# A change to a kernel

A Trainium2 kernel in raw Bass. Each change is traced through the code before it is run; then its result is given, and at the end why.

## The inputs

From the reference program:

~~~python
kernel_name = 'mk_conv_seq_d2_conv_nchw64_fa0c7b'
~~~

The reference program's inputs, by name, type and shape:

~~~text
x: float32 [8, 64, 256, 256]
L0_conv_qkv_w: float32 [64, 192]
L0_conv_qkv_b: float32 [192]
L0_conv_proj_w: float32 [64, 64]
L0_conv_proj_b: float32 [64]
L0_conv_rpb_table: float32 [225, 4]
L0_conv_norm1_g: float32 [64]
L0_conv_norm1_b: float32 [64]
L0_conv_norm2_g: float32 [64]
L0_conv_norm2_b: float32 [64]
L0_conv_ffn_w1: float32 [64, 256]
L0_conv_ffn_b1: float32 [256]
L0_conv_ffn_w2: float32 [256, 64]
L0_conv_ffn_w2_b: float32 [64]
L0_conv_dw_w: float32 [64, 1, 3, 3]
L0_conv_dw_b: float32 [64]
L1_conv_conv_w: float32 [72, 64]
L1_conv_bn_gamma: float32 [72]
L1_conv_bn_beta: float32 [72]
L1_conv_bn_mean: float32 [72]
L1_conv_bn_var: float32 [72]
L1_conv_lamb_l: float32 [64]
L1_conv_lamb_h: float32 [64]
L1_conv_inside_all: float32 [64, 1, 1]
~~~

## The kernel

This version passes the check below. Parts that the changes do not touch are left out, as marked.

~~~python
from contextlib import ExitStack
import concourse.bass as bass
from concourse import mybir
F32 = mybir.dt.float32
BF16 = mybir.dt.bfloat16
F16 = mybir.dt.float16
ALU = mybir.AluOpType
ACT = mybir.ActivationFunctionType
AX = mybir.AxisListType
C = 64
WS = 8
NH = 4
HD = C // NH
HID = 256
IMG = 256
B = 8
PAIRS = B // 2
TILES = IMG // WS
TOK = WS * IMG
NW = IMG // WS
BANK = 512
NCH = TOK // BANK
ROUNDS = NW // 2
LN_EPS = 1e-5
BN_EPS = 1e-5
G = 8
K2 = 9
YROWS = 10 + IMG
Y0 = 9
HC = HID // 128
FLUSH_STEPS = 3 + 2 + 7 + 2 + 2 + 3 + 3
TAPS = [t for t in range(K2) if t != K2 // 2]
PE_TAPS = TAPS[:4]
DVE_TAPS = TAPS[4:]
HALF = WS // 2
CONV_STEPS = 8 + 1 + 8
def halves():
    return ((0, slice(0, 64)), (1, slice(64, 128)))
def bass_window_block(nc, a, out):
    with ExitStack() as ctx:
        def sb(name, shape, dt=F32):
            return ctx.enter_context(nc.sbuf_tensor(name, shape, dt))
        def sem(name):
            return ctx.enter_context(nc.semaphore(name))
        ident = sb("ident", [128, 128])
        ident_bf = sb("ident_bf", [128, 128], BF16)
        centre = sb("centre", [128, 128])
        mean_of = sb("mean_of", [128, 2])
        headmask = sb("headmask", [128, NH])
        gsel = sb("gsel", [G * K2, C])
        kmask = sb("kmask", [G * K2, K2])
        mean_all = sb("mean_all", [128, 128])
        pick_row = sb("pick_row", [96, 16, 128], BF16)
        pick_max = sb("pick_max", [128, NCH, 2, 8, 128], BF16)
        w_u = sb("w_u", [128, NH, 128])
        b_u = sb("b_u", [128, NH])
        w_v = sb("w_v", [128, C])
        w_p = sb("w_p", [128, 2, 2, 128])
        b_p = sb("b_p", [128, 1])
        w_1 = sb("w_1", [128, HID])
        b_1 = sb("b_1", [128, HC])
        w_2 = sb("w_2", [128, HC, C])
        b_y = sb("b_y", [128, 1])
        taps0 = sb("taps0", [128, K2])
        bias_t = sb("bias_t", [128, NH, 64])
        bias_s = sb("bias_s", [128, NH, 64], F16)
        twice = sb("twice", [128, 128], F16)
# ... lines 68 to 80 left out
        lf_k = sb("lf_k", [G * K2, 2, K2])
        taps1 = sb("taps1", [128, K2])
        l1c = sb("l1c", [128, 8])
        const1 = sb("const1", [128, 1])
        half_neg = sb("half_neg", [128, 32])
        x_in = sb("x_in", [128, TOK])
        xb = sb("xb", [128, TOK])
        sq = sb("sq", [128, TOK])
        z1 = sb("z1", [128, NW, 64])
        z_bd = sb("z_bd", [128, NW, 128])
        u = sb("u", [128, NW, NH, 64])
        v = sb("v", [128, NW, 2, 2, 33])
        var = sb("var", [128, 32])
        rstd = sb("rstd", [128, 32])
        rstd3 = sb("rstd3", [128, 96], BF16)
        rstd_t = sb("rstd_t", [96, 128], BF16)
        zero32 = sb("zero32", [128, 32])
        mx = sb("mx", [128, 128], BF16)
        mx_t = sb("mx_t", [128, 128], BF16)
        rsum = sb("rsum", [128, 2, 8])
        o_n = sb("o_n", [128, 2, 128])
        o_t = sb("o_t", [128, 4, 128])
        x1 = sb("x1", [128, WS + 2, IMG + 2])
        z2 = sb("z2", [128, TOK])
        hid = sb("hid", [128, 2, 4, BANK])
        prob = hid[:, 0, :, :]
        f = sb("f", [128, WS + 1, IMG])
        acc = sb("acc", [128, 2])
        tot = sb("tot", [128, 1])
        mean2 = sb("mean2", [128, 2])
        flags = sb("flags", [128, 2])
        y_in = sb("y_in", [128, WS + 2, IMG + 2])
        res = sb("res", [128, WS, IMG])
        y_end = u[:, :, :, :].rearrange("p a b c -> p (a b c)")[:, 0:2 * 10 * 258].rearrange(
            "p (n r w) -> p n r w", n=2, r=10)
        res_end = hid[:, :, :, :].rearrange("p n j t -> p n (j t)").rearrange("p n (r w) -> p n r w", w=IMG)
        diag = sq[:, 0:len(PE_TAPS) * 128].rearrange("p (m c) -> p m c", c=128)
        ps = ctx.enter_context(nc.psum_tensor("ps", [128, 8, BANK], F32))
        stat_bank, proj_bank, s_bank, o_bank, t_bank = 2, 3, 4, 6, 7
        m_bank = stat_bank
        u_banks = (7, 3)
        f_banks = (2, 3, 6, 7)
        y_dram = nc.dram_tensor("y_scratch", [B, C, YROWS, IMG], F32, kind="Internal").ap()
        names = """const_loaded prep_mm prep_ev dve_chain dve_prep bn_root bn_var flush_chain pool_prep ready z_init
            x_loaded ln_mm ln_read squared stats var_ready rstd_ready pool_step rstd_tp rstd_copied
            zbd_ready u_mm u_ready guard_mm guard_max v_mm v_ready max_tp max_copied
            score_mm exp_done pv_mm o_recip o_ready o_tp o_copied proj_mm xb_ready x1_ready f1_mm gelu_done f2_mm
            f_ready conv_step f_shift f_centre y_done y_stored tot_step flush_step flush_done lf_mm lf_act lf_dve
            phase2_ready row_fix y_loaded edge_done tap_first tap_step res_done out_stored
            e_diag e_loaded0 e_loaded1 e_edge0 e_edge1 e_first0 e_first1 e_step0 e_step1 e_mm0 e_mm1
            e_read0 e_read1 e_done0 e_done1 e_stored0 e_stored1""".split()
        S = {n: sem(n) for n in names}
        xv = a["x"].rearrange("b c (i h) w -> b i c (h w)", h=WS)
        ctx.enter_context(nc.allow_non_contiguous_dma(reason="small weights"))
        block = ctx.enter_context(nc.Block())
        QB, PB, G1, B1N, G2, B2N, FB, DB, VB, KB = range(10)
        n_const = [0]
        @block.sync
        def _(sp):
            def ld(dst, src):
                sp.dma_start(dst, src).then_inc(S["const_loaded"], 16)
                n_const[0] += 16
            ld(ident[:], a["c_ident"])
            ld(centre[:], a["c_centre"])
            ld(mean_of[:], a["c_mean"])
            ld(headmask[:], a["c_head"])
            ld(gsel[:], a["c_gsel"])
            ld(kmask[:], a["c_kmask"])
            qkv_b = a["qkv_b"].rearrange("(k c o) -> k c o", k=3, o=1)
            def column(name):
                return a[name].rearrange("(c o) -> c o", o=1)
            for s, h in halves():
                ld(raw_w[h, :], a["qkv_w"])
                ld(raw_p[h, :], a["proj_w"])
                ld(raw_1[h, :], a["ffn_w1"])
                for k, src in ((QB, qkv_b[0]), (KB, qkv_b[1]), (VB, qkv_b[2]), (PB, column("proj_b")),
                               (G1, column("norm1_g")), (B1N, column("norm1_b")), (G2, column("norm2_g")),
                               (B2N, column("norm2_b")), (FB, column("ffn_w2_b")), (DB, column("dw_b"))):
                    ld(cols[h, k:k + 1], src)
                ld(taps0[h, :], a["dw_w"].rearrange("c o i j -> c (o i j)"))
                ld(l1c[h, 0:1], column("lamb_l"))
                ld(l1c[h, 1:2], column("lamb_h"))
                ld(l1c[h, 2:3], a["inside_all"].rearrange("c a b -> c (a b)"))
                ld(conv_w_t[h, :], a["conv_w"].rearrange("g c -> c g"))
            ld(b_1[:], a["ffn_b1"].rearrange("(k p) -> p k", k=HC))
            ld(w_2[:], a["ffn_w2"].rearrange("(k p) c -> p k c", k=HC))
            for k, name in enumerate(("bn_gamma", "bn_beta", "bn_mean", "bn_var")):
                ld(bn[:, k:k + 1], column(name))
            tab = a["rpb_t"]
            for m in range(64):
                r0, c0 = WS - 1 - m // WS, WS - 1 - m % WS
                for s in range(2):
                    src = tab.rearrange("h (r c) -> h r c", c=2 * WS - 1)[:, r0:r0 + WS, c0:c0 + WS]
                    ld(bias_t[64 * s + m:64 * s + m + 1, :, :].rearrange("p h (r c) -> p h r c", c=WS),
                       src.rearrange("(o h) r c -> o h r c", o=1))
            sp.wait_ge(S["z_init"], 1)
            for w in range(2):
                for h2 in range(2):
                    for s in range(2):
                        for hp in range(2):
                            p0 = 64 * w + 32 * hp + 16 * s
                            ld(w_p[p0:p0 + 16, w, h2, 64 * s:64 * s + 64],
                               a["proj_w"][HD * (2 * hp + h2):HD * (2 * hp + h2 + 1), :])
            def load_x(p, i):
                for s, h in halves():
                    sp.dma_start(x_in[h, :], xv[p + PAIRS * s, i, :, :]).then_inc(S["x_loaded"], 16)
            def fix_rows(p):
                sp.wait_ge(S["y_stored"], (p + 1) * 32 * (TILES + 2))
                for s in range(2):
                    yb = y_dram[p + PAIRS * s, :, :, :]
                    sp.dma_start(yb[:, Y0 - 1, :], yb[:, Y0 + 1, :]).then_inc(S["row_fix"], 16)
                    sp.dma_start(yb[:, Y0 + IMG, :], yb[:, Y0 + IMG - 2, :]).then_inc(S["row_fix"], 16)
                sp.wait_ge(S["row_fix"], (p + 1) * 64)
            def load_y(p, i, dst, signal):
                for s, h in halves():
                    sp.dma_start(dst[h, :, 1:257], y_dram[p + PAIRS * s, :, bass.ds(i * WS + Y0 - 1, WS + 2), :]
                                 ).then_inc(S[signal], 16)
            def store_res(p, i, src, signal):
                for s, h in halves():
                    sp.dma_start(out[p + PAIRS * s, :, bass.ds(i * WS, WS), :], src[h, :, :]).then_inc(S[signal], 16)
            def x_after(T, p, i):
                sp.wait_ge(S["xb_ready"], T + 2)
                sp.wait_ge(S["ln_read"], 16 * T + 12)
                load_x(p, i)
            def out_tile(N, p, i, more):
                sp.wait_ge(S["res_done"], N + 1)
                store_res(p, i, res, "out_stored")
                sp.wait_ge(S["out_stored"], 32 * N + 32)
                if more:
                    load_y(p, i + 1, y_in, "y_loaded")
            load_x(0, 0)
            sp.wait_ge(S["xb_ready"], 1)
            sp.wait_ge(S["ln_read"], 4)
            load_x(0, 1)
            with sp.Fori(0, TILES - 2) as i:
                x_after(i, 0, i + 2)
            x_after(TILES - 2, 1, 0)
            x_after(TILES - 1, 1, 1)
            fix_rows(0)
            load_y(0, 0, y_in, "y_loaded")
            with sp.Fori(1, PAIRS - 1) as p:
                with sp.Fori(0, TILES - 2) as i:
                    x_after(p * TILES + i, p, i + 2)
                    out_tile((p - 1) * TILES + i, p - 1, i, True)
# ... lines 225 to 237 left out
            fix_rows(P3)
            sp.wait_ge(S["phase2_ready"], PAIRS)
            for n in range(2):
                load_y(P3, n, y_end[:, n, :, :], f"e_loaded{n}")
            with sp.Fori(0, TILES // 2 - 1) as j:
                for n in range(2):
                    sp.wait_ge(S[f"e_done{n}"], j + 1)
                    store_res(P3, 2 * j + n, res_end[:, n, :, :], f"e_stored{n}")
                    load_y(P3, 2 * j + 2 + n, y_end[:, n, :, :], f"e_loaded{n}")
            for n in range(2):
                sp.wait_ge(S[f"e_done{n}"], TILES // 2)
                store_res(P3, TILES - 2 + n, res_end[:, n, :, :], f"e_stored{n}")
            for n in range(2):
                sp.wait_ge(S[f"e_stored{n}"], 32 * (TILES // 2))
            sp.wait_ge(S["out_stored"], 32 * TILES * P3)
        @block.gpsimd
        def _(pool):
            add, sub = ALU.add, ALU.subtract
            nc.gpsimd.memset(half_neg[:], -0.5).then_inc(S["pool_prep"], 1)
            nc.gpsimd.memset(zero32[:], 0.0).then_inc(S["pool_prep"], 1)
            pool.wait_ge(S["pool_prep"], 2)
            pool.wait_ge(S["bn_var"], 1)
            nc.gpsimd.tensor_tensor(bn[:, 7:8], bn[:, 6:7], half_neg[0:G * K2, 0:1], ALU.pow).then_inc(S["bn_root"], 1)
            pool.wait_ge(S["ready"], 1)
            def root(n):
                tt = nc.gpsimd.tensor_tensor
                pool.wait_ge(S["var_ready"], n)
                tt(rstd[:], var[:], half_neg[:], ALU.pow).then_inc(S["pool_step"], 1)
                pool.wait_ge(S["pool_step"], 5 * n - 4)
                tt(rstd3[:, 0:32], rstd[:], zero32[:], add).then_inc(S["pool_step"], 1)
                pool.wait_ge(S["pool_step"], 5 * n - 3)
                tt(rstd[:], rstd[:], rstd3[:, 0:32], sub).then_inc(S["pool_step"], 1)
                pool.wait_ge(S["pool_step"], 5 * n - 2)
                tt(rstd3[:, 32:64], rstd[:], zero32[:], add).then_inc(S["pool_step"], 1)
                pool.wait_ge(S["pool_step"], 5 * n - 1)
                tt(rstd[:], rstd[:], rstd3[:, 32:64], sub).then_inc(S["pool_step"], 1)
                pool.wait_ge(S["pool_step"], 5 * n)
                tt(rstd3[:, 64:96], rstd[:], zero32[:], add).then_inc(S["rstd_ready"], 1)
            def residual_input(t):
                pool.wait_ge(S["x_loaded"], 32 * t + 32)
                nc.gpsimd.tensor_tensor(xb[:], x_in[:], b_p[:, 0:1].broadcast_to([128, TOK]),
                                        ALU.add).then_inc(S["xb_ready"], 1)
            residual_input(0)
            root(1)
            with pool.Fori(0, PAIRS) as p:
                with pool.Fori(0, TILES) as i:
                    T = p * TILES + i
                    root(2 * T + 2)
                    pool.wait_ge(S["x1_ready"], 4 * T + 4)
                    residual_input(T + 1)
                    root(2 * T + 3)
        @block.tensor
        def _(pe):
            mm = nc.tensor.matmul
            pe.wait_ge(S["dve_prep"], 1)
            M = ps[:, 7, :]
            for s, h in halves():
                mm(ps[h, 0, 0:64], gain_w[h, 0:64], centre[h, 64 * s:64 * s + 64], start=True, stop=True)
                mm(ps[h, 0, 64:128], gain_w[h, 64:128], centre[h, 64 * s:64 * s + 64], start=True, stop=True)
                mm(ps[h, 0, 128:192], centre[h, 64 * s:64 * s + 64], gain_w[h, 128:192], start=True, stop=True)
                mm(ps[h, 1, 0:HID], centre[h, 64 * s:64 * s + 64], gain_1[h, :], start=True, stop=True)
                for k in range(3):
                    mm(ps[h, 2, k:k + 1], raw_w[h, 64 * k:64 * k + 64], cols[h, B1N:B1N + 1], start=True, stop=True)
            for k in range(HC):
                mm(ps[:, 3, k:k + 1], raw_1[0:64, 128 * k:128 * k + 128], cols[0:64, B2N:B2N + 1],
                   start=True, stop=True)
            for hp in range(2):
                last = nc.tensor.transpose(ps[:, 4, 64 * hp:64 * hp + 64],
                                           bias_t[0:64, 2 * hp:2 * hp + 2, :].rearrange("p h n -> p (h n)"),
                                           ident[0:64, 0:64])
            last.then_inc(S["prep_mm"], 1)
            pe.wait_ge(S["prep_ev"], 1)
            for s, h in halves():
                for hh in range(NH):
                    mm(ps[h, 0, 64 * hh:64 * hh + 64], q_masked[h, hh, :], qk_t[h, 64:128], start=True, stop=True)
                    mm(ps[h, 1, hh:hh + 1], qk_t[h, 64:128], vecs[h, 4 + hh:5 + hh], start=True, stop=True)
                last = mm(ps[h, 2, 0:1], raw_p[h, :], vecs[h, 2:3], start=True, stop=True)
            last.then_inc(S["prep_mm"], 1)
            pe.wait_ge(S["ready"], 1)
            def hi(ap):
                return ap.bitcast(BF16)[:, 1::2]
            def norm_mean(base, n, rhs, first=False):
                if n >= 2 or not first:
                    pe.wait_ge(S["ln_read"], base + n - 1)
                mm(ps[:, n % 2, :], mean_all[:], rhs, start=True, stop=True).then_inc(S["ln_mm"], 1)
            def norm_stats(n, c):
                pe.wait_ge(S["squared"], 4 * n - 3 + c)
                for k in range(4 * c, 4 * c + 4):
                    last = mm(ps[:, stat_bank, 2 * k:2 * k + 2], sq[:, 128 * k:128 * k + 128], mean_of[:],
                              start=True, stop=True)
                if c == NCH - 1:
                    last.then_inc(S["stats"], 1)
            def norm_turn(n):
                pe.wait_ge(S["rstd_ready"], n)
                nc.tensor.transpose(ps[0:96, stat_bank, 64:128].bitcast(BF16), rstd3[:],
                                    ident_bf[:]).then_inc(S["rstd_tp"], 1)
            def norm_spread(base, n, ln, k, first=False):
                pe.wait_ge(S["rstd_copied"], ln)
                if n >= 2 or not first:
                    pe.wait_ge(S["ln_read"], base + n - 1)
                bank = n % 2
                for j in range(4):
                    last = mm(ps[:, bank, 128 * j:128 * j + 128], pick_row[:, 4 * k + j, :], rstd_t[:],
                              start=True, stop=True)
                last.then_inc(S["ln_mm"], 1)
            x_windows = x_in[:].rearrange("p (r w c) -> p w r c", r=WS, c=WS)
            z1_flat = z1[:].rearrange("p w t -> p (w t)")
            def x_chunk(k):
                return x_windows[:, 8 * k:8 * k + 8, :, :]
            def x1_chunk(k):
                return x1[:, 2 + 2 * k:4 + 2 * k, 1:257]
            def project_u(g, k, hh):
                n = 4 * k + hh
                if n >= 4:
                    pe.wait_ge(S["u_ready"], 16 * g + n - 1)
                mm(ps[:, u_banks[n % 2] if n >= 2 else s_bank + n, :], w_u[:, hh, :], z1_flat[:, BANK * k:BANK * k + BANK],
                   start=True, stop=True).then_inc(S["u_mm"], 1)
                if k:
                    guard(g, k - 1, hh)
            def project_v(g, k):
                pe.wait_ge(S["zbd_ready"], 4 * g + k + 1)
                if k:
                    pe.wait_ge(S["v_ready"], 4 * g + k)
                for w8 in range(8):
                    last = mm(ps[:, o_bank, 64 * w8:64 * w8 + 64], z_bd[:, 8 * k + w8, :], w_v[:],
                              start=True, stop=True)
                last.then_inc(S["v_mm"], 1)
            def guard(g, k, j):
                n = 4 * k + j
                hp, w4 = j // 2, j % 2
                pe.wait_ge(S["u_ready"], 16 * g + 4 * k + 2 * hp + 2)
                if n >= 2:
                    pe.wait_ge(S["guard_max"], 16 * g + n - 1)
                bank = s_bank + n % 2
                mm(ps[:, bank, :], ident_bf[:], bias_g[:, hp:hp + 1, :].broadcast_to([128, 8, 64]),
                   start=True, stop=False, skip_group_check=True)
                for q in range(4):
                    w = 8 * k + 4 * w4 + q
                    last = mm(ps[:, bank, 128 * q:128 * q + 128],
                              hi(u[:, w, 2 * hp:2 * hp + 2, :].rearrange("p a n -> p (a n)")),
                              hi(z_bd[:, w, :]), start=False, stop=(q == 3), skip_group_check=True)
                last.then_inc(S["guard_mm"], 1)
            def max_turn(g):
                pe.wait_ge(S["guard_max"], 16 * g + 16)
                nc.tensor.transpose(ps[:, s_bank, 0:64].bitcast(BF16), mx[:], ident_bf[:]).then_inc(S["max_tp"], 1)
            def rounds(T):
                def scores(r):
                    bank = s_bank + r % 2
                    if r >= 2:
                        pe.wait_ge(S["exp_done"], 16 * T + r - 1)
                    mm(ps[:, bank, :], twice[:], bias_s[:].rearrange("p h n -> p (h n)").unsqueeze(1).broadcast_to(
                        [128, 2, 256]), start=True, stop=False, skip_group_check=True)
                    for w2 in range(2):
                        w = 2 * r + w2
                        for hp in range(2):
                            mm(ps[:, bank, 256 * w2 + 128 * hp:256 * w2 + 128 * hp + 128],
                               pick_max[:, w // 8, hp, w % 8, :], mx_t[:], start=False, stop=False,
                               skip_group_check=True)
                        last = mm(ps[:, bank, 256 * w2:256 * w2 + 256], z_bd[:, w, :],
                                  u[:, w, :, :].rearrange("p h n -> p (h n)"), start=False,
                                  stop=True, skip_group_check=True)
                    last.then_inc(S["score_mm"], 1)
                def values(r):
                    pe.wait_ge(S["exp_done"], 16 * T + r + 1)
                    if r:
                        pe.wait_ge(S["o_ready"], 32 * T + 2 * r)
                    for w2 in range(2):
                        for hp in range(2):
                            c = 66 * (2 * w2 + hp)
                            last = mm(ps[:, o_bank, c:c + 66],
                                      prob[:, r % 4, 256 * w2 + 128 * hp:256 * w2 + 128 * hp + 128],
                                      v[:, 2 * r + w2, hp, :, :].rearrange("p s d -> p (s d)"), start=True, stop=True)
                    last.then_inc(S["pv_mm"], 1)
                def turn(r):
                    pe.wait_ge(S["o_ready"], 32 * T + 2 * r + 2)
                    if r % 4 == 0 and r:
                        pe.wait_ge(S["o_copied"], 4 * T + r // 4)
                    nc.tensor.transpose(ps[:, t_bank, 128 * (r % 4):128 * (r % 4) + 128], o_n[:, r % 2, :],
                                        ident[:]).then_inc(S["o_tp"], 1)
                def project(q):
                    pe.wait_ge(S["o_copied"], 4 * T + q + 1)
                    if q:
                        pe.wait_ge(S["x1_ready"], 4 * T + q)
                    for w2 in range(2):
                        for h2 in range(2):
                            last = mm(ps[:, proj_bank, 256 * w2:256 * w2 + 256], w_p[:, w2, h2, :],
                                      o_t[:, :, 64 * h2:64 * h2 + 64], start=(h2 == 0), stop=(h2 == 1))
                    last.then_inc(S["proj_mm"], 1)
                PROJECT_AT = (7, 11, 15, ROUNDS + 2)
                for r in range(ROUNDS + 3):
# ... lines 428 to 454 left out
            def up(T, k):
                pe.wait_ge(S["ln_read"], 16 * T + 21 + k)
                for hc in range(HC):
                    for s, h in halves():
                        j = 2 * hc + s
                        if k:
                            pe.wait_ge(S["gelu_done"], 16 * T + 4 * (k - 1) + j + 1)
                        mm(ps[:, f_banks[j], :], w_1[h, 128 * hc:128 * hc + 128], z2[h, BANK * k:BANK * k + BANK],
                           start=True, stop=True).then_inc(S["f1_mm"], 1)
            def down(T, k):
                if k >= 2:
                    pe.wait_ge(S["f_ready"], 4 * T + k + 1)
                for s, h in halves():
                    for hc in range(HC):
                        j = 2 * hc + s
                        pe.wait_ge(S["gelu_done"], 16 * T + 4 * k + j + 1)
                        last = mm(ps[h, s_bank + k % 2, :], w_2[:, hc, :], hid[:, k % 2, j, :],
                                  start=(hc == 0), stop=(hc == HC - 1))
                last.then_inc(S["f2_mm"], 1)
            pe.wait_ge(S["x_loaded"], 32)
            for k in range(4):
# ... lines 476 to 488 left out
            with pe.Fori(0, PAIRS) as p:
                with pe.Fori(0, TILES) as i:
                    T = p * TILES + i
                    g = T + 1
                    X = 8 + 16 * T
# ... lines 494 to 545 left out
                pe.wait_ge(S["flush_done"], p + 1)
                mm(ps[0:G * K2, m_bank, 0:2], conv_w_t[:], mean2[:], start=True, stop=True).then_inc(S["lf_mm"], 1)
                pe.wait_ge(S["lf_dve"], 2 * p + 2)
                for s, h in halves():
                    last = mm(ps[h, m_bank, 64:64 + K2], gsel[:], lf_k[:, s, :], start=True, stop=True)
                last.then_inc(S["lf_mm"], 1)
                pe.wait_ge(S["phase2_ready"], p + 1)
            def second_taps(j, n, first):
                pe.wait_ge(S[f"e_edge{n}"], j + 1)
                if not first:
                    pe.wait_ge(S[f"e_done{n}"], j)
                for k in range(NCH):
                    for m, t in enumerate(PE_TAPS):
                        last = mm(ps[:, 4 * n + k, :], diag[:, m, :],
                                  y_end[:, n, t // 3 + 2 * k:t // 3 + 2 * k + 2, t % 3:t % 3 + IMG],
                                  start=(m == 0), stop=(m == len(PE_TAPS) - 1))
                    last.then_inc(S[f"e_mm{n}"], 1)
            pe.wait_ge(S["e_diag"], len(PE_TAPS))
            for n in range(2):
                second_taps(0, n, True)
# ... lines 566 to 569 left out
        def _(act):
            actf = nc.scalar.activation
            def store_y(p, i, rows, r0=0):
                for s, h in halves():
                    act.dma_start(y_dram[p + PAIRS * s, :, bass.ds(i * WS, rows), :],
                                  f[h, r0:r0 + rows, :]).then_inc(S["y_stored"], 16)
            act.wait_ge(S["ready"], 1)
            def square(k, d, read):
                act.wait_ge(S["ln_read"], read)
                actf(sq[:, BANK * k:BANK * k + BANK], d[:, BANK * k:BANK * k + BANK], ACT.Square).then_inc(
                    S["squared"], 1)
            def copy_rstd(n):
                act.wait_ge(S["rstd_tp"], n)
                actf(rstd_t[:], ps[0:96, stat_bank, 64:128].bitcast(BF16), ACT.Copy).then_inc(S["rstd_copied"], 1)
            z1_flat = z1[:].rearrange("p w t -> p (w t)")
            def diagonal(k, read):
                act.wait_ge(S["ln_read"], read)
                for s, h in halves():
                    last = actf(z_bd[h, 8 * k:8 * k + 8, 64 * s:64 * s + 64], z1[h, 8 * k:8 * k + 8, :], ACT.Copy)
                last.then_inc(S["zbd_ready"], 1)
            def take_uv(g, k, read, beside=None, early=None):
                for hh in range(NH):
# ... lines 592 to 603 left out
                for s, h in halves():
                    last = actf(v[h, 8 * k:8 * k + 8, :, s, 0:32],
                                ps[h, o_bank, :].rearrange("p (w a d) -> p w a d", w=8, a=2), ACT.Copy)
                last.then_inc(S["v_ready"], 1)
            def copy_max(g):
                act.wait_ge(S["max_tp"], g + 1)
                actf(mx_t[:], ps[:, s_bank, 0:64].bitcast(BF16), ACT.Copy).then_inc(S["max_copied"], 1)
            for k in range(4):
                square(k, z1_flat, k + 1)
# ... lines 613 to 616 left out
            def body(T, p, i, second):
                g = T + 1
                def copy_o(q):
                    act.wait_ge(S["o_tp"], 16 * T + 4 * q + 4)
                    if q:
                        act.wait_ge(S["proj_mm"], 4 * T + q)
                    actf(o_t[:, :, :].rearrange("p a b -> p (a b)"), ps[:, t_bank, :],
                         ACT.Copy).then_inc(S["o_copied"], 1)
                for r in range(ROUNDS):
                    if r == ROUNDS - 1:
                        copy_rstd(2 * T + 2)
                    act.wait_ge(S["score_mm"], 16 * T + r + 1)
                    if r >= 4:
                        act.wait_ge(S["pv_mm"], 16 * T + r - 3)
                    actf(prob[:, r % 4, :], ps[:, s_bank + r % 2, :], ACT.Exp).then_inc(S["exp_done"], 1)
                    if r >= 6 and (r - 6) % 4 == 0:
                        copy_o((r - 6) // 4)
# ... lines 634 to 641 left out
                    if second and r == 11:
                        act.wait_ge(S["y_loaded"], 32 * (T - TILES) + 32)
                        actf(res[:], y_in[:, 1:9, 1:257], ACT.Identity, bias=const1[:, 0:1],
                             scale=taps1[:, 4:5]).then_inc(S["tap_first"], 1)
                    if r == 14:
                        act.wait_ge(S["y_done"], T + 1)
                        store_y(p, i, WS)
                def beside(k, hh):
                    if (k, hh) == (0, 1):
                        act.wait_ge(S["y_stored"], 32 * (T + 2 * p + 1))
                        actf(f[:, 0, :], f[:, WS, :], ACT.Copy).then_inc(S["f_shift"], 1)
                    if (k, hh) == (0, 3):
                        act.wait_ge(S["x1_ready"], 4 * T + 4)
                        actf(f[:, 1:5, :], x1[:, 2:6, 1:257], ACT.Copy, scale=taps0[:, 4:5]).then_inc(
                            S["f_centre"], 1)
                    if (k, hh) == (1, 3):
                        act.wait_ge(S["f_shift"], T + 1)
                        actf(f[:, 5:9, :], x1[:, 6:10, 1:257], ACT.Copy, scale=taps0[:, 4:5]).then_inc(
                            S["f_centre"], 1)
                    if (k, hh) in ((1, 1), (1, 2), (2, 0), (2, 1)):
                        c = 2 * (k - 1) + hh - (k == 1)
                        square(c, z2, 16 * T + (15, 16, 18, 19)[c])
                for k in range(NCH):
                    take_uv(g, k, 16 * T + (13, 14, 17, 20)[k], beside, (lambda: copy_o(3)) if k == 0 else None)
                copy_rstd(2 * T + 3)
                for k in range(NCH):
                    for j in range(4):
                        act.wait_ge(S["f1_mm"], 16 * T + 4 * k + j + 1)
                        if k >= 2 and j == 0:
                            act.wait_ge(S["f2_mm"], 4 * T + k - 1)
                        actf(hid[:, k % 2, j, :], ps[:, f_banks[j], :], ACT.Gelu,
                             bias=b_1[:, j // 2:j // 2 + 1]).then_inc(S["gelu_done"], 1)
                    if k == 0:
                        copy_max(g)
            def flush(p):
                act.wait_ge(S["flush_step"], 2 * p + 1)
                actf(f[:, 0, :], f[:, 0, :], ACT.Identity, bias=b_y[:, 0:1], accum_out=acc[:, 0:1])
                actf(f[:, 1:WS, :], f[:, 1:WS, :], ACT.Identity, bias=b_y[:, 0:1],
                     accum_out=acc[:, 1:2]).then_inc(S["lf_act"], 1)
                act.wait_ge(S["lf_act"], 3 * p + 1)
                store_y(p, TILES, WS)
                act.wait_ge(S["flush_step"], 2 * p + 2)
                actf(f[:, WS, :], f[:, WS, :], ACT.Identity, bias=b_y[:, 0:1],
                     accum_out=acc[:, 0:1]).then_inc(S["lf_act"], 1)
                act.wait_ge(S["lf_act"], 3 * p + 2)
                store_y(p, TILES + 1, 1, WS)
                act.wait_ge(S["lf_dve"], 2 * p + 1)
                actf(lf[:], lf[:], ACT.Tanh).then_inc(S["lf_act"], 1)
            with act.Fori(0, TILES) as i:
                body(i, 0, i, False)
            flush(0)
            with act.Fori(1, PAIRS) as p:
                with act.Fori(0, TILES) as i:
                    body(p * TILES + i, p, i, True)
                flush(p)
            act.wait_ge(S["phase2_ready"], PAIRS)
            def second_first(j, n, first):
                y = y_end[:, n, :, :]
                act.wait_ge(S[f"e_loaded{n}"], 32 * j + 32)
                actf(y[:, :, 0:1], y[:, :, 2:3], ACT.Copy)
                actf(y[:, :, 257:258], y[:, :, 255:256], ACT.Copy).then_inc(S[f"e_edge{n}"], 1)
                if not first:
                    act.wait_ge(S[f"e_stored{n}"], 32 * j)
                actf(res_end[:, n, :, :], y[:, 1:9, 1:257], ACT.Identity, bias=const1[:, 0:1],
                     scale=taps1[:, 4:5]).then_inc(S[f"e_first{n}"], 1)
            for n in range(2):
                second_first(0, n, True)
            with act.Fori(1, TILES // 2) as j:
                for n in range(2):
                    second_first(j, n, False)
        @block.vector
        def _(dve):
            V = nc.vector
            step = [0]
            def chain(ins):
                step[0] += 1
                ins.then_inc(S["dve_chain"], 1)
                dve.wait_ge(S["dve_chain"], step[0])
            chain(V.memset(w_p[:].rearrange("p a b c -> p (a b c)"), 0.0))
            V.memset(w_u[:].rearrange("p a b -> p (a b)"), 0.0).then_inc(S["z_init"], 1)
            chain(V.memset(x1[:].rearrange("p a b -> p (a b)"), 0.0))
            chain(V.memset(v[:].rearrange("p w a s d -> p (w a s d)"), 0.0))
            for s, h in halves():
                chain(V.memset(v[h, :, :, s, 32:33], 1.0))
            chain(V.memset(z_bd[:].rearrange("p w t -> p (w t)"), 0.0))
            chain(V.memset(f[:].rearrange("p a b -> p (a b)"), 0.0))
            dve.wait_ge(S["const_loaded"], n_const[0])
            chain(V.tensor_copy(ident_bf[:], ident[:]))
            for j in range(3):
                chain(V.tensor_copy(pick_row[32 * j:32 * j + 32, :, :].rearrange("r k (s c) -> r (k s) c", s=2),
                                    ident[32 * j:32 * j + 32, 32 * j:32 * j + 32].unsqueeze(2).broadcast_to([32, 32, 64])))
            chain(V.tensor_scalar(mean_all[:].rearrange("p (s c) -> p s c", s=2),
                                  mean_of[:].unsqueeze(2).broadcast_to([128, 2, 64]), 1.0, None, ALU.mult))
            for s, h in halves():
                chain(V.tensor_scalar(twice[h, :].rearrange("p (a m) -> p a m", a=2),
                                      ident[h, 64 * s:64 * s + 64].unsqueeze(1).broadcast_to([64, 2, 64]),
# ... lines 738 to 745 left out
            rest = sq[:, 0:256].rearrange("p (h n) -> p h n", h=NH)
            chain(V.tensor_copy(bias_s[:], bias_t[:]))
            chain(V.tensor_tensor(rest, bias_t[:], bias_s[:], ALU.subtract))
            chain(V.tensor_scalar(bias_s[64:128, :, :], rest[64:128, :, :], 2.0 ** 11, None, ALU.mult))
            chain(V.tensor_scalar(gain_w[:], raw_w[:], cols[:, G1:G1 + 1], None, ALU.mult))
# ... lines 751 to 773 left out
            chain(V.scalar_tensor_tensor(l1c[:, 5:6], l1c[:, 2:3], -1.0, l1c[:, 0:1], ALU.mult, ALU.mult))
            V.tensor_scalar(bn[:, 6:7], bn[:, 3:4], BN_EPS, None, ALU.add).then_inc(S["bn_var"], 1)
            V.memset(tot[:], 0.0).then_inc(S["f_ready"], 2)
            chain(V.memset(flags[:], 0.0))
# ... lines 778 to 782 left out
            def d1(n, k):
                dve.wait_ge(S["ln_mm"], n)
                xp = x_in[:].rearrange("p (r w c) -> p w r c", r=WS, c=WS)[:, 8 * k:8 * k + 8, :, :]
                V.tensor_tensor(z1[:, 8 * k:8 * k + 8, :].rearrange("p w (r c) -> p w r c", c=WS), xp,
                                ps[:, k % 2, :].rearrange("p (w r c) -> p w r c", w=8, c=WS),
                                ALU.subtract).then_inc(S["ln_read"], 1)
            def variance(n):
                dve.wait_ge(S["stats"], n)
                V.tensor_scalar(var[:], ps[:, stat_bank, 0:32], LN_EPS, None, ALU.add).then_inc(S["var_ready"], 1)
            def apply1(n, bank, k):
                dve.wait_ge(S["ln_mm"], n)
                zk = z1[:, 8 * k:8 * k + 8, :].rearrange("p w t -> p (w t)")
                V.tensor_tensor(zk, zk, ps[:, bank, :], ALU.mult).then_inc(S["ln_read"], 1)
            def row_max(g, k, j):
                n = 4 * k + j
                dve.wait_ge(S["guard_mm"], 16 * g + n + 1)
                V.tensor_reduce(mx[:, 8 * n:8 * n + 8], ps[:, s_bank + n % 2, :].rearrange("p (w m) -> p w m", w=8),
                                AX.X, ALU.max).then_inc(S["guard_max"], 1)
            def residual(T, q):
                dve.wait_ge(S["proj_mm"], 4 * T + q + 1)
                dve.wait_ge(S["xb_ready"], T + 1)
                for w2 in range(2):
                    w0 = 8 * q + w2
                    last = V.tensor_tensor(
                        x1[:, 2:10, 1:257].rearrange("p r (w c) -> p w r c", c=WS)[:, w0:w0 + 7:2, :, :],
                        ps[:, proj_bank, 256 * w2:256 * w2 + 256].rearrange("p (w r c) -> p w r c", w=4, r=WS),
                        xb[:].rearrange("p (r w c) -> p w r c", r=WS, c=WS)[:, w0:w0 + 7:2, :, :],
                        ALU.add)
                last.then_inc(S["x1_ready"], 1)
            def conv_tap(n, rows, src, dst, wait):
                t = TAPS[n]
                return V.scalar_tensor_tensor(dst, src[:, t // 3:t // 3 + rows, t % 3:t % 3 + IMG],
                                              wait[:, t:t + 1], dst, ALU.mult, ALU.add)
            dve.wait_ge(S["x_loaded"], 32)
            for k in range(4):
# ... lines 818 to 826 left out
            def body(T, second):
                g = T + 1
                X = 8 + 16 * T
                N = T - TILES
                def d2(n, k):
                    dve.wait_ge(S["ln_mm"], X + n + 1)
                    V.tensor_tensor(z2[:, BANK * k:BANK * k + BANK].rearrange("p (r w) -> p r w", r=2),
                                    x1[:, 2 + 2 * k:4 + 2 * k, 1:257],
                                    ps[:, n % 2, :].rearrange("p (r w) -> p r w", r=2),
                                    ALU.subtract).then_inc(S["ln_read"], 1)
                def apply2(n, k):
                    dve.wait_ge(S["ln_mm"], X + n + 1)
                    zk = z2[:, BANK * k:BANK * k + BANK]
                    V.tensor_tensor(zk, zk, ps[:, n % 2, :], ALU.mult).then_inc(S["ln_read"], 1)
                def conv_half(m, before, known=False):
                    if not known:
                        dve.wait_ge(S["conv_step"], before - 1)
                    r0 = HALF * (m % 2)
                    conv_tap(m // 2, HALF, x1[:, r0:r0 + HALF + 2, :], f[:, r0:r0 + HALF, :], taps0).then_inc(
                        S["conv_step"], 1)
                def second_half(m):
                    if m == 0:
                        dve.wait_ge(S["tap_first"], N + 1)
                        dve.wait_ge(S["edge_done"], N + 1)
                    elif m > 1:
                        dve.wait_ge(S["tap_step"], 15 * N + m - (m < 15))
                    r0 = HALF * (m % 2)
                    conv_tap(m // 2, HALF, y_in[:, r0:r0 + HALF + 2, :], res[:, r0:r0 + HALF, :], taps1).then_inc(
                        S["tap_step" if m < 15 else "res_done"], 1)
                for r in range(ROUNDS):
# ... lines 857 to 861 left out
                    O = ps[:, o_bank, 0:264].rearrange("p (g d) -> p g d", d=33)
# ... lines 863 to 925 left out
                dve.wait_ge(S["y_done"], T + 1)
                V.scalar_tensor_tensor(tot[:], acc[:, 0:1], flags[:, 0:1], tot[:], ALU.mult, ALU.add).then_inc(
                    S["tot_step"], 1)
                dve.wait_ge(S["tot_step"], 4 * T + 1)
                V.scalar_tensor_tensor(tot[:], acc[:, 1:2], flags[:, 1:2], tot[:], ALU.mult, ALU.add).then_inc(
                    S["tot_step"], 1)
                V.tensor_copy(flags[:, 0:1], flags[:, 1:2]).then_inc(S["tot_step"], 1)
# ... lines 933 to 936 left out
                def second_halves():
                    nonlocal m2
                    for _ in range(beside.pop(0)):
                        second_half(m2)
                        m2 += 1
# ... lines 942 to 949 left out
                for k in range(NCH):
                    dve.wait_ge(S["f2_mm"], 4 * T + k + 1)
                    fk = f[:, 1 + 2 * k:3 + 2 * k, :]
                    V.tensor_tensor(fk, fk, ps[:, s_bank + k % 2, :].rearrange("p (r w) -> p r w", r=2),
                                    ALU.add).then_inc(S["f_ready"], 1)
                    if k < 3:
                        second_halves()
                dve.wait_ge(S["f_ready"], 4 * T + 6)
            def finish(p):
                n_fl = [0]
                def flush(ins):
                    n_fl[0] += 1
                    ins.then_inc(S["flush_chain"], 1)
                    dve.wait_ge(S["flush_chain"], FLUSH_STEPS * p + n_fl[0])
# ... lines 964 to 981 left out
                V.tensor_scalar(lf[:], ps[0:G * K2, m_bank, 0:2], bn[:, 4:5], bn[:, 5:6], ALU.mult,
                                ALU.add).then_inc(S["lf_dve"], 1)
                dve.wait_ge(S["lf_act"], 3 * p + 3)
                V.tensor_scalar(lf_k[:, 0, :], kmask[:], lf[:, 0:1], None, ALU.mult)
# ... lines 986 to 1003 left out
            for m, t in enumerate(PE_TAPS):
                V.tensor_scalar(diag[:, m, :], ident[:], taps1[:, t:t + 1], None, ALU.mult).then_inc(S["e_diag"], 1)
            with dve.Fori(0, TILES // 2) as j:
                for n in range(2):
                    y, r, nt = y_end[:, n, :, :], res_end[:, n, :, :], len(DVE_TAPS)
                    dve.wait_ge(S[f"e_edge{n}"], j + 1)
                    dve.wait_ge(S[f"e_first{n}"], j + 1)
                    for m, t in enumerate(DVE_TAPS):
                        V.scalar_tensor_tensor(r, y[:, t // 3:t // 3 + WS, t % 3:t % 3 + IMG], taps1[:, t:t + 1], r,
                                               ALU.mult, ALU.add).then_inc(S[f"e_step{n}"], 1)
                        dve.wait_ge(S[f"e_step{n}"], nt * j + m + 1)
                    for k in range(NCH):
# ... lines 1016 to 1019 left out
                        V.tensor_tensor(rk, rk, ps[:, 4 * n + k, :].rearrange("p (r w) -> p r w", r=2),
                                        ALU.add).then_inc(S[f"e_read{n}" if k < NCH - 1 else f"e_done{n}"], 1)
_INS = ["qkv_w", "proj_w", "ffn_w1", "ffn_w2", "qkv_b", "proj_b", "norm1_g", "norm1_b", "norm2_g", "norm2_b",
        "ffn_b1", "ffn_w2_b", "dw_w", "dw_b"]
# ... lines 1024 to 1038 left out
def kernel(**inputs):
# ... lines 1040 to 1052 left out
    aps = {n[3:]: nc.dram_tensor(n, v.shape, _mybir.dt.from_np(v.dtype), kind="ExternalInput").ap()
           for n, v in arrays.items()}
    out = nc.dram_tensor("out_0", arrays["in_x"].shape, _mybir.dt.float32, kind="ExternalOutput").ap()
# ... lines 1056 to 1059 left out
~~~

## The check

Each version is built for the chip and then run in the instruction-level simulator with its race detector on. The run must end, and the outputs must be finite and agree with the reference within bounds. A version can fail by a data race, a semaphore race, a deadlock, NaN or inf, wrong values, a read of memory that it has not written, or a refusal by the build. The simulator fills memory that was never written with NaN and refuses most reads of bytes that still belong to an earlier tile.

## Change 1, to the kernel above

~~~diff
--- before.py
+++ after.py
@@ -30,7 +30,8 @@
 HC = HID // 128
 FLUSH_STEPS = 3 + 2 + 7 + 2 + 2 + 3 + 3
 TAPS = [t for t in range(K2) if t != K2 // 2]
-PE_TAPS = TAPS[:4]
+PE_TAPS = TAPS[:3]
+ACT_TAP = TAPS[3]
 DVE_TAPS = TAPS[4:]
 HALF = WS // 2
 CONV_STEPS = 8 + 1 + 8
@@ -114,6 +115,7 @@
         y_end = u[:, :, :, :].rearrange("p a b c -> p (a b c)")[:, 0:2 * 10 * 258].rearrange(
             "p (n r w) -> p n r w", n=2, r=10)
         res_end = hid[:, :, :, :].rearrange("p n j t -> p n (j t)").rearrange("p n (r w) -> p n r w", w=IMG)
+        tap_end = (z2[:].rearrange("p (r w) -> p r w", w=IMG), xb[:].rearrange("p (r w) -> p r w", w=IMG))
         diag = sq[:, 0:len(PE_TAPS) * 128].rearrange("p (m c) -> p m c", c=128)
         ps = ctx.enter_context(nc.psum_tensor("ps", [128, 8, BANK], F32))
         stat_bank, proj_bank, s_bank, o_bank, t_bank = 2, 3, 4, 6, 7
@@ -127,7 +129,7 @@
             score_mm exp_done pv_mm o_recip o_ready o_tp o_copied proj_mm xb_ready x1_ready f1_mm gelu_done f2_mm
             f_ready conv_step f_shift f_centre y_done y_stored tot_step flush_step flush_done lf_mm lf_act lf_dve
             phase2_ready row_fix y_loaded edge_done tap_first tap_step res_done out_stored
-            e_diag e_loaded0 e_loaded1 e_edge0 e_edge1 e_first0 e_first1 e_step0 e_step1 e_mm0 e_mm1
+            e_diag e_tap0 e_tap1 e_loaded0 e_loaded1 e_edge0 e_edge1 e_first0 e_first1 e_step0 e_step1 e_mm0 e_mm1
             e_read0 e_read1 e_done0 e_done1 e_stored0 e_stored1""".split()
         S = {n: sem(n) for n in names}
         xv = a["x"].rearrange("b c (i h) w -> b i c (h w)", h=WS)
@@ -169,10 +171,11 @@
             tab = a["rpb_t"]
             for m in range(64):
                 r0, c0 = WS - 1 - m // WS, WS - 1 - m % WS
-                for s in range(2):
-                    src = tab.rearrange("h (r c) -> h r c", c=2 * WS - 1)[:, r0:r0 + WS, c0:c0 + WS]
-                    ld(bias_t[64 * s + m:64 * s + m + 1, :, :].rearrange("p h (r c) -> p h r c", c=WS),
-                       src.rearrange("(o h) r c -> o h r c", o=1))
+                src = tab.rearrange("h (r c) -> h r c", c=2 * WS - 1)[:, r0:r0 + WS, c0:c0 + WS]
+                ld(bias_t[m:m + 1, :, :].rearrange("p h (r c) -> p h r c", c=WS),
+                   src.rearrange("(o h) r c -> o h r c", o=1))
+            sp.wait_ge(S["const_loaded"], n_const[0])
+            ld(bias_t[64:128, :, :], bias_t[0:64, :, :])
             sp.wait_ge(S["z_init"], 1)
             for w in range(2):
                 for h2 in range(2):
@@ -286,6 +289,11 @@
                     pool.wait_ge(S["x1_ready"], 4 * T + 4)
                     residual_input(T + 1)
                     root(2 * T + 3)
+            with pool.Fori(0, TILES // 2) as j:
+                for n in range(2):
+                    pool.wait_ge(S[f"e_tap{n}"], j + 1)
+                    nc.gpsimd.tensor_tensor(res_end[:, n, :, :], res_end[:, n, :, :], tap_end[n],
+                                            add).then_inc(S[f"e_first{n}"], 1)
         @block.tensor
         def _(pe):
             mm = nc.tensor.matmul
@@ -358,9 +366,11 @@
                 pe.wait_ge(S["zbd_ready"], 4 * g + k + 1)
                 if k:
                     pe.wait_ge(S["v_ready"], 4 * g + k)
-                for w8 in range(8):
-                    last = mm(ps[:, o_bank, 64 * w8:64 * w8 + 64], z_bd[:, 8 * k + w8, :], w_v[:],
-                              start=True, stop=True)
+                mm(ps[:, o_bank, 0:64], z_bd[:, 8 * k, :], w_v[:], start=True, stop=True)
+                for w8 in range(1, 8):
+                    for s, h in halves():
+                        last = mm(ps[h, o_bank, 64 * w8:64 * w8 + 64], z1[h, 8 * k + w8, :], w_v[h, :],
+                                  start=True, stop=True)
                 last.then_inc(S["v_mm"], 1)
             def guard(g, k, j):
                 n = 4 * k + j
@@ -703,7 +713,11 @@
                 if not first:
                     act.wait_ge(S[f"e_stored{n}"], 32 * j)
                 actf(res_end[:, n, :, :], y[:, 1:9, 1:257], ACT.Identity, bias=const1[:, 0:1],
-                     scale=taps1[:, 4:5]).then_inc(S[f"e_first{n}"], 1)
+                     scale=taps1[:, 4:5])
+                t = ACT_TAP
+                act.wait_ge(S[f"e_edge{n}"], j + 1)
+                actf(tap_end[n], y[:, t // 3:t // 3 + WS, t % 3:t % 3 + IMG], ACT.Copy,
+                     scale=taps1[:, t:t + 1]).then_inc(S[f"e_tap{n}"], 1)
             for n in range(2):
                 second_first(0, n, True)
             with act.Fori(1, TILES // 2) as j:
~~~

### Trace

1. The hunks in order.
- `PE_TAPS = TAPS[:3]`, `ACT_TAP = TAPS[3]`: tap 3 leaves the PE. `DVE_TAPS` stays `TAPS[4:]`.
- `tap_end`: fp32 views [128, 8, 256] over `z2` and `xb`.
- Semaphores `e_tap0` and `e_tap1` are added.
- `bias_t`: 64 row loads into partitions 0-63, a wait on `const_loaded`, then an SBUF copy to 64-127.
- Pool: a closing loop adds `tap_end[n]` into `res_end` and increments `e_first{n}`.
- `project_v`: window 0 keeps `z_bd`; windows 1 to 7 use two half matmuls from `z1` into `o_bank`.
- `second_first`: the centre activation loses its increment; a tap activation increments `e_tap{n}`.

2. Tap bookkeeping. `TAPS` is [0,1,2,3,5,6,7,8], so PE has 0,1,2, ACT has 3, and DVE has 5,6,7,8. Each tap is used once and the centre remains in the first activation. `diag` is `sq[:, 0:384]`. DVE increments `e_diag` in a loop over `PE_TAPS`, three times, and PE waits for `len(PE_TAPS)` = 3. The `start`/`stop` flags in `second_taps` follow the same length. `nt` stays 4. The counts agree.

3. Shapes of the views. `TOK` is 2048, which gives 8 rows of 256. `res_end[:, n]` is 4*512 = 2048 elements, also 8 by 256. Tap 3 reads `y[:, 1:9, 0:256]`, again 8 by 256. The Pool add has three fp32 SBUF operands, which GpSimd may access. `add` is bound at the top of that block. No SBUF is added, and two semaphores raise the roughly ninety names, still below the 256 on the core, of which some are reserved.

4. Does the doubled bias still arrive? Formerly, for each m, rows m and 64+m got the same `src`. Now row m gets it and the copy moves 0-63 to 64-127, so row 64+m equals row m. The copy reads bytes that earlier DMAs wrote; the Trainium skill's DMA page says only the completion semaphore orders these. `sp.wait_ge(S["const_loaded"], n_const[0])` stands before `ld`, with `n_const[0]` equal to everything issued so far on that semaphore. No later DMA is in flight to fill the count, so the value is reached only when every load has its full 16. It closes.

5. Can that wait hang, or can DVE start early? The wait needs only DMAs already issued. DVE increments `z_init` before its own `const_loaded` wait, so no cycle appears. DVE waits for the final `n_const[0]`, which includes the copy through `ld`. The first readers of `bias_t[64:128]` in the printed lines follow that wait.

6. `project_v` values. Old: output row 64s+m is the sum over c in half s of `z_bd[c, w, 64s+m] * w_v[c]`, the other half being zero. New: `z1[h, w, :]` is [64, 64], `w_v[h, :]` is [64, 64], and the output lands at `ps[h, o_bank, 64*w8...]`. `diagonal` copies `z1[h]` into `z_bd[h, ..., 64*s:64*s+64]`, so the numbers are the same. For k=3, w8=7 the window is 31, within `NW` = 32, and columns end at 512, one bank.

7. Is `z1` written before these reads? PE waits `zbd_ready` at 4g+k+1. ACT issues that after `act.wait_ge(S["ln_read"], read)`, for instance 16T+13 for k=0, which is X+5, the fifth step and the first `apply1`. DVE's write of the chunk precedes that increment, so PE is ordered through ACT.

8. May DVE overwrite `z1` while PE reads it? The next write is `d1` in the following body, behind `dve.wait_ge(S["ln_mm"], n)`. That increment comes from a `norm_mean` matmul for the next tile. The tensor-engine page of the Trainium skill says matmuls start and finish in program order. Chunk 3's `project_v` for g feeds `v`, which the next tile's `values` consumes. The exact placement of the next `norm_mean` is in left-out lines. The printed indices (applies at 13, 14, 17, 20 and means restarting at 16(T+1)+9) put it in the next body. No printed line shows an overlap.

9. Do the half matmuls collide in PSUM? Half 0 uses row group 0-63 and writes partitions 0-63; half 1 uses 64-127 and writes 64-127. The Trainium skill's PSUM page measured the collision for two row tiles into one bank × quadrant; these are different quadrants, though the quoted vendor guide is stricter and speaks of the bank. The preparation uses the same diagonal form on bank 0 (`mm(ps[h, 0, 0:64], gain_w[h, 0:64], centre[h, ...])`), so the form is one the builder and simulator take. Every matmul has `start=True, stop=True` on its own columns, so clearing the bits loses no partial sum. The `v_mm` increment is on the last one, and program-order completion covers the other thirteen halves and window 0.

10. `second_first` on ACT. Tap 3 reads column 0, which the first edge copy writes. `act.wait_ge(S[f"e_edge{n}"], j + 1)` follows the second edge copy's increment, and ScalarE is strict FIFO. At j=0 it needs 1, at j=7 it needs 8, at j=15 it needs 16; each is this trip's own increment. The centre write to `res_end` has no increment but precedes the tap activation that raises `e_tap`, so Pool's wait covers both.

11. Chain per slot: ACT raises `e_tap{n}` to j+1, Pool waits for j+1 and adds, raising `e_first{n}` to j+1, and DVE waits for j+1. Each semaphore has one incrementing engine. Pool order is n=0 then n=1 per j, matching ACT. PE needs `e_edge` and `e_done` only, as formerly. With `TILES // 2` = 16 trips on each side, no wait is left over.

12. Is `tap_end[n]` overwritten while Pool reads trip j-1? For j ≥ 1 ACT waits `e_stored{n}` at 32*j. That store followed `e_done{n}` at j, which followed DVE's `e_first` wait, which followed the Pool add. The same path shows the reload of `y_end` comes after the tap activation's read.

13. First write of `xb` as scratch. Pool's last user write is `residual_input(128)` at T=127. After it Pool runs `root(257)`, whose `rstd_ready` leads to `rstd_tp` 257, and ACT waits for that in `copy_rstd(2 * T + 3)`. Pool's cores each work in order and completion joins all eight, so the `xb` write is done. DVE's `xb` reads end at `x1_ready` 512, which Pool waits for before that write.

14. First write of `z2`. PE's last reads are in `up(127, 3)`; ACT waits `f1_mm` for them before Gelu. ACT's own squares raise `squared`, which PE's `norm_stats` waits for ahead of the `rstd_tp` 257 that ACT waits for. DVE's last `apply2` precedes `up` through `ln_read`. `phase2_ready` follows as well. No reader remains.

15. Weighing. The tap moves from a PSUM sum to a Pool add in fp32, a rounding-size change. The riskiest new access is PE reading `z1` in `project_v`, closed against overwriting by `dve.wait_ge(S["ln_mm"], n)` together with matmul order, with placement partly unseen. The scratch reuse of `xb` is closed by `copy_rstd(2 * T + 3)`. No fault was found, so the forecast is that the version passes.

Verdict before the run: it passes the check (chance of passing: 87 in 100).

### Result

The version passed the check.

## Why change 1 passed

A near version failed with a data race:

~~~text
RaceCondition: Single-core race (core 0)
READ(u) without proper synchronization with prior op WRITE(u) which is Activation instruction #11175, but this READ is only synchronized with Activation instructions through #11174.
Prior Instruction I-2810 : ACT Activation wait:S[e_loaded0]>=32 out=[dt.float32@u_set:[[8192, 128], [258, 10]]] in=[dt.float32@u_set+2:[[8192, 128], [258, 10]], 0, 1, 0] func=ActivationFunctionType.Copy 
Current Instruction I-2813 : ACT Activation out=[dt.float32@z2_set:[[2048, 128], [1, 2048]]] in=[dt.float32@u_set+258:[[8192, 128], [258, 8], [1, 256]], 0, dt.float32@taps1_set+3:[[9, 128], [1, 1]], 0] func=ActivationFunctionType.Copy  update:S[e_tap0]++1
~~~

From that version to this one:

~~~diff
--- before.py
+++ after.py
@@ -716,4 +716,5 @@
                      scale=taps1[:, 4:5])
                 t = ACT_TAP
+                act.wait_ge(S[f"e_edge{n}"], j + 1)
                 actf(tap_end[n], y[:, t // 3:t // 3 + WS, t % 3:t % 3 + IMG], ACT.Copy,
                      scale=taps1[:, t:t + 1]).then_inc(S[f"e_tap{n}"], 1)
~~~

The place most easily broken is the new tap activation. `ACT_TAP` is tap 3, so it reads `y[:, 1:9, 0:256]`. Column 0 of those rows has just been written on the same engine by `actf(y[:, :, 0:1], y[:, :, 2:3], ACT.Copy)`. That copy has no increment of its own; the increment of `e_edge{n}` is on the second edge copy, behind it in the queue. `act.wait_ge(S[f"e_edge{n}"], j + 1)` therefore makes the activation wait for both edge copies.

The near version lacks only this line. Its message names the pair: I-2810 writes `u_set` with pattern [[8192, 128], [258, 10]], which is column 0 of ten rows. I-2813 reads `u_set+258`, row 1 from column 0, and is "only synchronized with Activation instructions through #11174" when the write is #11175. The rule comes from the message: issue order on the ACT queue does not order a read after a write there. The Trainium skill's VectorE page agrees, reporting stale same-engine reads, ScalarE's accumulator output used as the next `scale` among them.

The centre activation needs no such wait, since `y[:, 1:9, 1:257]` omits both edge columns. Its write of `res_end` reaches Pool through `e_tap{n}`, raised by the later tap activation. The near version on a chip is not run.

The trace in hindsight. Step 10 decided it: it names column 0, the edge copy that writes it, and the `e_edge` wait that covers it, with values 1, 8 and 16 right. One false step: step 3, "roughly ninety names"; the list holds 80 names before the change and 82 after, still below the 256 on the core, of which some are reserved. Steps 7 and 8 rest partly on left-out lines for the order of the `ln_read` and `ln_mm` increments; the pass supports the `z1` ordering in the simulator only. Step 15 ranks the `z1` read as riskiest, while the near run shows the tap read breaking once its wait is gone. The half-array matmuls of step 9 on a chip are not run.

To carry over. When an added ScalarE instruction reads bytes that an earlier ScalarE instruction writes, compare their columns and look for a wait on an increment of that write or of a later ScalarE compute instruction, or for an explicit drain; queue order alone is not enough.
